# A change to a kernel

A Trainium2 kernel in raw Bass. Each change is traced through the code before it is run; then its result is given, and at the end why.

## The inputs

The reference program's inputs, by name, type and shape:

~~~text
L0_attn_x: float32 [8, 512, 128]
L0_attn_Wq: float32 [128, 128]
L0_attn_bq: float32 [128]
L0_attn_Wk: float32 [128, 128]
L0_attn_bk: float32 [128]
L0_attn_Wv: float32 [128, 128]
L0_attn_bv: float32 [128]
L0_attn_Wo: float32 [128, 128]
L0_attn_bo: float32 [128]
L0_attn_head_mask: float32 [16]
L0_ffn_Wfc_s: float32 [128, 512]
L0_ffn_bfc_s: float32 [512]
L0_ffn_Wproj_s: float32 [512, 128]
L0_ffn_bproj_s: float32 [128]
L0_ffn_Wr: float32 [128, 8]
L0_ffn_Wfc: float32 [8, 128, 512]
L0_ffn_bfc: float32 [8, 512]
L0_ffn_Wproj: float32 [8, 512, 128]
L0_ffn_bproj: float32 [8, 128]
~~~

## The kernel

This version passes the check below. Parts that the changes do not touch are left out, as marked.

~~~python
import struct
import concourse.bass as bass
from concourse import mybir
from contextlib import ExitStack
B, S, C = 8, 512, 128
H, D = 16, 8
J = 4
HG = H // J
P = 128
NT = S // P
PARTS = 3
PR = PARTS * D
# ... lines 13 to 16 left out
E, F = 8, 512
NE = E + 1
FC = F // P
EPS = 1e-5
TWO_MINUS_ONES = struct.unpack("f", struct.pack("I", 0xBF80BF80))[0]
NG = B * HG
K2 = 2
NC = NT * K2
TR = 128
TH = TR // P
TILES = K2 * B * S // TR + E - 1
REGION = B * S + TR
ROW = C + 1
DEEP = 4
EARLY = 4
RING = 8
TABLE = -(-TILES // RING) * RING
# ... lines 34 to 36 left out
def block_kernel(nc, x, WqT, WkT, WvT, WoT, bq, bk, bv, bo, head_mask, W1, b1, W2, b2, Wr, ident, iota8,
                 tri, region_at, row_ids, dump_ids, thresholds, tri8, tile_ids, tile_slots, region_row, out):
    f32, bf16, u32 = mybir.dt.float32, mybir.dt.bfloat16, mybir.dt.uint32
# ... lines 40 to 45 left out
    with ctx:
        def sb(name, shape, dt=f32):
            return ctx.enter_context(nc.sbuf_tensor(name, shape, dt))
        def sem(name):
            return ctx.enter_context(nc.semaphore(name))
        wq_sb, wk_sb, wv_sb = sb("wq_sb", [P, C]), sb("wk_sb", [P, C]), sb("wv_sb", [P, C])
        wo_sb = sb("wo_sb", [P, C])
        bq_sb, bk_sb = sb("bq_sb", [P, 1]), sb("bk_sb", [P, 1])
        bv_sb, bo_sb = sb("bv_sb", [P, C]), sb("bo_sb", [P, C])
        mask_sb = sb("mask_sb", [P, 1])
        w1_sb, b1_sb = sb("w1_sb", [P, NE, F]), sb("b1_sb", [P, NE, FC])
        w2_sb = sb("w2_sb", [P, NE, FC, C])
        b2_sb = sb("b2_sb", [P, NE, C])
        wr_sb = sb("wr_sb", [P, E])
        id_sb, id_bf = sb("id_sb", [P, P]), sb("id_bf", [P, P], bf16)
        iota_sb = sb("iota_sb", [P, E])
        neg_half, e_const = sb("neg_half", [P, B * NT]), sb("e_const", [P, B * NT])
        x_sb = sb("x_sb", [P, B * NT, C])
        stats = sb("stats", [P, B * NT, 6])
        mean, mean_d = sb("mean", [P, B * NT]), sb("mean_d", [P, B * NT])
        dev, mean_d2 = sb("dev", [P, B * NT]), sb("mean_d2", [P, B * NT])
        quarter, mean_d2q = sb("quarter", [P, NT]), sb("mean_d2q", [P, NT])
        neg_mean, neg_shift = sb("neg_mean", [P, NT]), sb("neg_shift", [P, NT])
        var_eps, rstd = sb("var_eps", [P, B * NT]), sb("rstd", [P, B * NT])
        xn = sb("xn", [P, 2, NT, C])
# ... lines 71 to 77 stand in the diff
        v_op = sb("v_op", [P, HG, NT, J, 32])
        mx = sb("mx", [P, 2, J * NT])
        mx_parts = sb("mx_parts", [P, P], bf16)
        mxT = sb("mxT", [SHIFTS * J * NT, 2, P], bf16)
        probs = sb("probs", [P, NT, J, S])
        o_t = sb("o_t", [P, S // 32, 32])
        o_rec = sb("o_rec", [P, S // 32, 2])
        o_all = sb("o_all", [P, S // 32, HG, D])
        o_sb = sb("o_sb", [P, S])
        logits, top8 = sb("logits", [P, NT, E]), sb("top8", [P, NT, 8])
# ... lines 88 to 90 left out
        l_diff, l_exp = sb("l_diff", [P, B * NT]), sb("l_exp", [P, B * NT])
        l_sum, top_p = sb("l_sum", [P, B * NT]), sb("top_p", [P, K2, B * NT])
        ids_sb = sb("ids_sb", [P, B * NT, K2], u32)
# ... lines 94 to 102 left out
        slot_u = sb("slot_u", [P, NC], u32)
# ... lines 104 to 113 left out
        parts = probs.rearrange("p i j s -> p (i j s)").bitcast(bf16)[:, 0:DEEP * 2 * PARTS * S]
        parts = parts.rearrange("p (u w k s) -> p u w k s", u=DEEP, w=2, k=PARTS)
        at = [0]
        def place(rows, *shape):
            n, lo = 1, at[0]
            for d in shape:
# ... lines 120 to 126 stand in the diff
        past_n = place(1, TABLE, E).rearrange("p (t e) -> p t e", t=TABLE)
        yT_tile = xn.rearrange("p a n c -> p (a n c)")[:, 0:2 * TR].rearrange("p (a t) -> p a t", a=2)
        r_tile = rest.rearrange("p a w s -> p (a w s)")[:, 0:TQ * TH * C].rearrange("p (a h c) -> p a h c", a=TQ, h=TH)
        w1_cur = qk32.rearrange("p a w f -> p (a w) f")
        w2_cur = [op.rearrange("p j s -> p (j s)").bitcast(f32)[:, F * n:F * (n + 1)].rearrange("p (c n) -> p c n", c=FC)
                  for op in k_op[0:TQ // 2] for n in range(2)]
        hid = probs[:, 0:2, :, :]
        hid_tile = probs[:, 0, :, :].rearrange("p c s -> p (c s)")[:, 0:2 * FC * TR].rearrange("p (a c t) -> p a c t", a=2, c=FC)
        r_at = [probs[:, 2:4, :, :].rearrange("p x y s -> p (x y s)")[:, NT * K2 * C * n:NT * K2 * C * (n + 1)] for n in range(B // 2)]
        r_at += [op.rearrange("p j s -> p (j s)").bitcast(f32) for op in q_op]
        r_seq = [at.rearrange("p (n k c) -> p n k c", n=NT, k=K2) for at in r_at]
        y_tile = probs[:, 2, :, :].rearrange("p y s -> p (y s)")[:, 0:RING * TH * ROW].rearrange("p (u h c) -> p u h c", u=RING, h=TH)
        ps = ctx.enter_context(nc.psum_tensor("ps", [P, 8, 512], f32))
        s_w1st, s_wom = sem("first_weights_loaded"), sem("wo_masked")
# ... lines 141 to 146 stand in the diff
        s_qk32, s_hi, s_rest = sem("qk32_ready"), sem("first_parts_ready"), sem("rest_ready")
        s_mid, s_lo, s_v, s_scr = sem("second_parts_ready"), sem("third_parts_ready"), sem("v_stored"), [sem(f"scratch_stored{u}") for u in range(DEEP)]
        s_ld = [sem(f"qk_op_loaded{g}") for g in range(HG)]
        s_sh = [sem(f"shift_rows_loaded{g}") for g in range(HG)]
        s_sa, s_max = sem("row_scores_in_psum"), sem("row_maxima_taken")
        s_ms, s_msp, s_mxTp, s_mxT = sem("max_split_steps"), sem("max_parts_ready"), sem("mxT_in_psum"), sem("mxT_ready")
        s_sb, s_exp = sem("key_scores_in_psum"), sem("probs_ready")
        s_vop, s_pv = sem("v_op_ready"), sem("pv_key_tiles_done")
        s_ot, s_orec, s_onrm, s_o = sem("o_transposed"), sem("o_reciprocal"), sem("o_normalised"), sem("o_ready")
        s_xbo, s_ap, s_x2 = sem("x_plus_bias"), sem("attention_projected"), sem("x2_ready")
        s_y, s_yTp, s_yT = sem("y_rows_ready"), sem("yT_in_psum"), sem("yT_ready")
        s_lgp, s_rt, s_gd, s_ge = sem("logits_in_psum"), sem("router_steps"), sem("logit_differences"), sem("logit_exps")
        s_fillrows, s_sl, s_yn, s_bn = sem("filling_rows_set"), sem("slot_sums"), sem("y_ready"), sem("ln2_begun")
        s_l2, s_scale, s_nb = sem("ln2_steps"), sem("ln2_scales_ready"), sem("ln2_normalising")
        s_lgc, s_ch, s_rkc = sem("logits_copied"), sem("experts_chosen"), sem("ranks_copied")
        s_sum, s_at = sem("count_folds"), sem("slot_folds")
        s_rk, s_slot, s_tab = sem("ranks_in_psum"), sem("slots_ready"), sem("table_steps")
        s_put, s_fill, s_route = sem("slots_written"), sem("filling_written"), sem("routing_constants")
        s_up, s_gelu, s_dn, s_mix = sem("shared_up_in_psum"), sem("shared_hidden_ready"), sem("shared_down_in_psum"), sem("shared_added")
        s_yl = [sem(f"y_tile_loaded{u}") for u in range(RING)]
        s_tT, s_tyT, s_tup, s_th = sem("tile_T_in_psum"), sem("tile_yT_ready"), sem("tile_up_in_psum"), sem("tile_hidden_ready")
        s_tdn, s_w1c, s_w2c, s_rid = sem("tile_down_in_psum"), sem("tile_w1_ready"), sem("tile_w2_ready"), sem("tile_row_ids")
        s_rt2, s_res = sem("tile_result_ready"), [sem(f"results_written{u}") for u in range(TQ)]
        s_rl, s_gate, s_b2s, s_fin = [sem(f"results_loaded{u}") for u in range(B)], sem("gate_steps"), sem("shared_bias_added"), sem("combined")
        s_partp, s_finp = sem("pool_combine_steps"), sem("combined_by_pool")
        s_part, s_cn, s_cntp = sem("first_choice_added"), sem("slot_steps"), sem("counts_in_psum")
        s_go, s_out = sem("scatter_steps"), sem("stored")
        def wait(eng, s, n):
            if not (isinstance(n, int) and n <= 0):
                eng.wait_ge(s, n)
# ... lines 177 to 187 left out
        N_WFFN = 2 * NE + 2
# ... lines 189 to 192 left out
        UP0, DN0 = 0, 4
        BK_TT, BK_TU, BK_TD = 0, 2, 6
        BK_S, BK_A, BK_O, BK_M = 0, 2, 6, 7
# ... lines 196 to 203 left out
        R, Q = 4, 2
        def e_tile(b, i):
            return b * NT + i
        def key_banks(b, hg):
            return J if isinstance(b, int) and b == B - 1 and hg >= HG - 2 else 2
        N_MAT = 4
        L2 = 9
        N_PAD = 5 + HG
        HALF_OUT = 16
        QUARTERS = [slice(32 * c, 32 * c + 32) for c in range(P // 32)]
        N_PADS, N_TAB = 2, N_MAT + 13
        BY_DVE = tuple(b for b in range(B) if b not in BY_POOL)
        ORDER = [("shared" if c == "s" else "routed", int(b)) for c, b in "r0 s4 r1 r4 s5 r5 r6 s6 r7 s7".split()]
        block = ctx.enter_context(nc.Block())
        @block.sync
        def _(sp):
            by_tile = x.rearrange("(n p) c -> p n c", p=P)
            first, others = TILE_PARTS
            sp.dma_start(x_sb[:, first, :], by_tile[:, first, :]).then_inc(s_x[0], 16)
            for dst, src in ((id_sb, ident), (wq_sb, WqT), (wk_sb, WkT)):
                sp.dma_start(dst[:, :], src).then_inc(s_w1st, 16)
            for dst, src in ((bq_sb, bq), (bk_sb, bk)):
                sp.dma_start(dst[:, :], src.rearrange("(c o) -> c o", o=1)).then_inc(s_w1st, 16)
            sp.dma_start(wv_sb[:, :], WvT).then_inc(s_w1st, 16)
            sp.dma_start(x_sb[:, others, :], by_tile[:, others, :]).then_inc(s_x[1], 16)
# ... lines 229 to 233 left out
            for j in range(J):
                src = WoT.rearrange("(g j d) n -> j g d n", g=HG, j=J)[j]
                sp.dma_start(wo_sb[32 * j:32 * j + 32, :], src).then_inc(s_wo, 16)
# ... lines 237 to 239 left out
            sp.dma_start(ids_sb[:, :, :], row_ids.rearrange("(n p) k -> p n k", p=P)).then_inc(s_route, 16)
# ... lines 241 to 345 left out
        def _(pool):
# ... lines 347 to 349 left out
            def ln1_rstd(n):
                some = slice(2 * NT * n, 2 * NT * (n + 1))
# ... lines 352 to 390 left out
            def ln2_scales(b):
                some, n = slice(0, NT), b * L2
                even, odd = stats[:, some, 0:3], stats[:, some, 3:6]
                pool.wait_ge(s_st, (B // 2) * 7 + b + 1)
                wait(pool, s_yn, b)
                nc.gpsimd.tensor_tensor(mean_d[:, some], even[:, :, 1], odd[:, :, 1], ALU.subtract).then_inc(s_l2, 1)
                nc.gpsimd.tensor_tensor(mean[:, some], even[:, :, 1], odd[:, :, 1], ALU.add).then_inc(s_l2, 1)
                nc.gpsimd.tensor_tensor(dev[:, some], even[:, :, 2], odd[:, :, 2], ALU.add).then_inc(s_l2, 1)
                pool.wait_ge(s_l2, n + 3)
                nc.gpsimd.tensor_tensor(mean_d2[:, some], mean_d[:, some], mean_d[:, some], ALU.mult).then_inc(s_l2, 1)
                nc.gpsimd.tensor_scalar(neg_mean[:, :], mean[:, some], -0.5, None, ALU.mult).then_inc(s_l2, 1)
                nc.gpsimd.tensor_scalar(dev[:, some], dev[:, some], 1.0 / C, EPS, ALU.mult, ALU.add).then_inc(s_l2, 1)
                pool.wait_ge(s_l2, n + 6)
                nc.gpsimd.tensor_tensor(mean_d2q[:, :], mean_d2[:, some], quarter[:, :], ALU.mult).then_inc(s_l2, 1)
                pool.wait_ge(s_l2, n + 7)
                nc.gpsimd.tensor_tensor(var_eps[:, some], mean_d2q[:, :], dev[:, some], ALU.add).then_inc(s_l2, 1)
                pool.wait_ge(s_l2, n + 8)
                nc.gpsimd.tensor_tensor(rstd[:, some], var_eps[:, some], neg_half[:, some], ALU.pow).then_inc(s_l2, 1)
                pool.wait_ge(s_l2, n + 9)
# ... lines 410 to 419 stand in the diff
                m = mx[:, g % 2, :]
                pool.wait_ge(s_max, (g + 1) * (J * NT // 2))
                wait(pool, s_mxTp, g)
                nc.gpsimd.tensor_copy(mx_parts[:, 0:J * NT], m).then_inc(s_ms, 1)
# ... lines 424 to 431 stand in the diff
                pool.wait_ge(s_apc, b + 1)
                sl = x_sb[:, b * NT:(b + 1) * NT, :]
                nc.gpsimd.tensor_tensor(sl, sl, projected[:, :].rearrange("p (n c) -> p n c", c=C), ALU.add).then_inc(s_x2, 1)
            def count_rows(b):
                pool.wait_ge(s_ch, b + 1)
                nc.gpsimd.tensor_tensor(sum4[:, :, :], chosen[:, 0:NC // 2, :], chosen[:, NC // 2:NC, :], ALU.add).then_inc(s_sum, 1)
                nc.gpsimd.tensor_tensor(l_diff[:, b * NT:(b + 1) * NT], top8[:, :, 1], top8[:, :, 0], ALU.subtract).then_inc(s_gd, 1)
                pool.wait_ge(s_sum, 2 * b + 1)
                nc.gpsimd.tensor_tensor(sum2[:, :, :], sum4[:, 0:2, :], sum4[:, 2:4, :], ALU.add).then_inc(s_sum, 1)
                pool.wait_ge(s_sum, 2 * b + 2)
                pool.wait_ge(s_cn, (b + 1) * Q)
                nc.gpsimd.tensor_tensor(seq_n[:, :], sum2[:, 0, :], sum2[:, 1, :], ALU.add).then_inc(s_cn, 1)
            def find_slots(b):
                pool.wait_ge(s_cn, (b + 1) * Q + 1)
                pool.wait_ge(s_rk, b + 1)
                nc.gpsimd.tensor_tensor(run_bf[:, :], run_bf[:, :], seq_n[:, :], ALU.add).then_inc(s_cn, 1)
                pool.wait_ge(s_rkc, b + 1)
                nc.gpsimd.tensor_tensor(at_f[:, :, :], at_f[:, :, :], chosen[:, :, :], ALU.mult).then_inc(s_at, 1)
                pool.wait_ge(s_at, 4 * b + 1)
                nc.gpsimd.tensor_tensor(at4[:, :, :], at_f[:, :, 0:E // 2], at_f[:, :, E // 2:E], ALU.add).then_inc(s_at, 1)
                pool.wait_ge(s_at, 4 * b + 2)
                nc.gpsimd.tensor_tensor(at2[:, :, :], at4[:, :, 0:2], at4[:, :, 2:4], ALU.add).then_inc(s_at, 1)
                pool.wait_ge(s_at, 4 * b + 3)
                nc.gpsimd.tensor_tensor(slot_f[:, :], at2[:, :, 0], at2[:, :, 1], ALU.add).then_inc(s_at, 1)
                pool.wait_ge(s_at, 4 * b + 4)
                nc.gpsimd.tensor_copy(slot_u[:, :], slot_f[:, :]).then_inc(s_slot, 1)
            def put_rows(b, i, k):
                if i == 0 and k == 0:
                    pool.wait_ge(s_y, b + 1)
# ... lines 461 to 467 stand in the diff
            pool.wait_ge(s_wo, 16 * J)
            pool.wait_ge(s_w, 16 * N_W)
            nc.gpsimd.tensor_scalar(wo_sb[:, :], wo_sb[:, :], mask_sb[:, 0:1], None, ALU.mult).then_inc(s_wom, 1)
            pool.wait_ge(s_xn, B)
            with pool.Fori(0, B) as b:
                sl = x_sb[:, bass.ds(b * NT, NT), :]
                nc.gpsimd.tensor_tensor(sl, sl, bo_sb[:, :].unsqueeze(1).to_broadcast([P, NT, C]), ALU.add).then_inc(s_xbo, 1)
            pool.wait_ge(s_route, 16 * N_ROUTE)
            nc.gpsimd.tensor_copy(fill_sb[:, :, :, C:ROW].bitcast(u32), dump_sb[:, 0:E, :, :]).then_inc(s_fillrows, 1)
# ... lines 477 to 479 left out
            def gather_and_route(b):
                g, last = b * HG, b == B - 1
                max_split(g + 1)
                for n in range(NC):
                    if n == NC // 2:
# ... lines 485 to 487 left out
                    if n == NC - 1 and b > 0:
                        residual(b - 1)
                    if b > 1:
# ... lines 491 to 496 stand in the diff
                    y_row_ids(b - 1)
                if not last:
# ... lines 499 to 501 left out
                if b > 0:
                    count_rows(b - 1)
                    find_slots(b - 1)
# ... lines 505 to 511 stand in the diff
            pool.wait_ge(s_gd, B)
            nc.gpsimd.tensor_tensor(l_exp[:, :], e_const[:, :], l_diff[:, :], ALU.pow).then_inc(s_ge, 1)
            def put_results(t, v):
                pool.wait_ge(s_rt2, t + 1)
                pool.sem_inc(s_go, 1)
# ... lines 517 to 525 left out
            pool.wait_ge(s_mix, EARLY)
            for n, b in enumerate(BY_POOL):
                some, r = slice(NT * b, NT * (b + 1)), r_seq[b]
                gates = top_p[:, :, some].rearrange("p k n -> p n k").unsqueeze(3).to_broadcast([P, NT, K2, C])
                pool.wait_ge(s_rl[b], 16)
                nc.gpsimd.tensor_tensor(r, r, gates, ALU.mult).then_inc(s_partp, 1)
                pool.wait_ge(s_partp, 2 * n + 1)
                nc.gpsimd.tensor_tensor(r[:, :, 0, :], r[:, :, 0, :], r[:, :, 1, :], ALU.add).then_inc(s_partp, 1)
                pool.wait_ge(s_partp, 2 * n + 2)
                nc.gpsimd.tensor_tensor(x_sb[:, some, :], x_sb[:, some, :], r[:, :, 0, :], ALU.add).then_inc(s_finp, 1)
        @block.scalar
        def _(act):
            act.wait_ge(s_w1st, 16 * N_W1ST)
            def copy_xnT(b, par):
                act.wait_ge(s_xnTp, b + 1)
                wait(act, s_vp, b - 1)
                nc.scalar.activation(xnT[:, par, :], ps[:, par, :], ACT.Copy).then_inc(s_xnT, 1)
            def first_parts(b, par, u, it):
                for w, (ready, bias) in enumerate(((s_qp, bq_sb), (s_kp, bk_sb))):
                    act.wait_ge(ready, b + 1)
                    wait(act, s_rest, 2 * (b - 2) + w + 1)
                    nc.scalar.activation(qk32[:, par, w, :], ps[:, 2 + 2 * w + par, :], ACT.Identity,
                                         bias=bias[:, 0:1]).then_inc(s_qk32, 1)
                    act.wait_ge(s_qk32, 2 * b + w + 1)
                    wait(act, s_scr[u], it * (16 * N_SCR))
                    nc.scalar.activation(parts[:, u, w, 0, :], qk32[:, par, w, :], ACT.Copy).then_inc(s_hi, 1)
            def second_parts(b, par, u):
                for w in range(2):
                    act.wait_ge(s_rest, 2 * b + w + 1)
                    nc.scalar.activation(parts[:, u, w, 1, :], rest[:, par, w, :], ACT.Copy).then_inc(s_mid, 1)
            def split(b, par, u, it):
                first_parts(b, par, u, it)
                if b + 1 in XNT_ACT:
                    copy_xnT(b + 1, 1 - par)
                if not (isinstance(b, int) and b == 0):
                    second_parts(b - 1, 1 - par, (u - 1) % DEEP)
            for u in range(DEEP):
                split(u, u % 2, u, 0)
            for u in range(DEEP):
                split(B - DEEP + u, u % 2, u, 1)
            second_parts(B - 1, 1, DEEP - 1)
# ... lines 567 to 578 stand in the diff
                act.wait_ge(s_vop, (b + 1) * HG)
                nc.scalar.activation(yT[:, b, :], ps[:, BK_M, :], ACT.Copy).then_inc(s_yT, 1)
            def copy_logits(b):
                act.wait_ge(s_lgp, b + 1)
                wait(act, s_rt, b * R)
                nc.scalar.activation(logits[:, :, :], ps[:, BK_M, 0:NT * E].rearrange("p (n e) -> p n e", e=E), ACT.Copy).then_inc(s_lgc, 1)
            def copy_ranks(b):
                act.wait_ge(s_rk, b + 1)
                wait(act, s_slot, b)
                nc.scalar.activation(at_f[:, :, :], ps[:, BK_M, 0:NC * E].rearrange("p (c e) -> p c e", e=E), ACT.Copy).then_inc(s_rkc, 1)
            def copy_projection(b):
                act.wait_ge(s_ap, b + 1)
                wait(act, s_x2, b)
                nc.scalar.activation(projected[:, :], ps[:, BK_M, :], ACT.Copy).then_inc(s_apc, 1)
            def max_out(b, hg):
# ... lines 594 to 599 left out
                nc.scalar.activation(mxT[:, hg % 2, :], ps[0:SHIFTS * J * NT, BK_M, 0:P], ACT.Copy).then_inc(s_mxT, 1)
            max_out(0, 0)
            def exps(b):
                first, last_b = isinstance(b, int) and b == 0, isinstance(b, int) and b == B - 1
                for hg in range(HG):
                    g = b * HG + hg
                    for i in range(NT):
                        wait(act, s_pv, (g - 1) * NT + i + 1)
                        for j in range(J):
# ... lines 609 to 621 left out
                                copy_yT(b - 1)
                            if step == LOGITS_STEP and not first:
                                copy_logits(b - 1)
# ... lines 625 to 647 stand in the diff
                for c in range(FC):
                    if c % 2 == 0:
                        act.wait_ge(s_tup, t * (FC // 2) + c // 2 + 1)
                    if c == 0:
                        wait(act, s_tdn, t - 1)
                    nc.scalar.activation(hid_tile[:, par, c, :], ps[:, BK_TU + 2 * par + c // 2, TR * (c % 2):TR * (c % 2 + 1)],
                                         ACT.Gelu_apprx_tanh, bias=b1_cur[:, v, c:c + 1]).then_inc(s_th, 1)
# ... lines 655 to 665 left out
        def _(dve):
            nc.vector.memset(mx_parts[:, :], 0.0).then_inc(s_idbf, 1)
            def moments(some, steps, at, part):
                even, odd = stats[:, some, 0:3], stats[:, some, 3:6]
                if part == 0:
                    dve.wait_ge(steps, at)
                    nc.vector.tensor_tensor(mean_d[:, some], even[:, :, 1], odd[:, :, 1], ALU.subtract).then_inc(steps, 1)
                    nc.vector.tensor_tensor(mean[:, some], even[:, :, 1], odd[:, :, 1], ALU.add).then_inc(steps, 1)
                    nc.vector.tensor_tensor(dev[:, some], even[:, :, 2], odd[:, :, 2], ALU.add).then_inc(steps, 1)
                elif part == 1:
                    dve.wait_ge(steps, at + 3)
                    nc.vector.tensor_tensor(mean_d2[:, some], mean_d[:, some], mean_d[:, some], ALU.mult).then_inc(steps, 1)
                    nc.vector.tensor_scalar(mean[:, some], mean[:, some], 0.5, None, ALU.mult).then_inc(steps, 1)
                    nc.vector.tensor_scalar(dev[:, some], dev[:, some], 1.0 / C, EPS, ALU.mult, ALU.add).then_inc(steps, 1)
                else:
                    dve.wait_ge(steps, at + 6)
                    nc.vector.scalar_tensor_tensor(out=var_eps[:, some], in0=mean_d2[:, some], scalar=0.25, in1=dev[:, some],
                                                   op0=ALU.mult, op1=ALU.add).then_inc(s_ve, 1)
            def ln1(n):
                some = slice(2 * NT * n, 2 * NT * (n + 1))
# ... lines 686 to 689 left out
                last.then_inc(s_st, 1)
# ... lines 691 to 738 left out
            def out_norm(b, pair, step):
# ... lines 740 to 748 left out
                elif step == 2:
# ... lines 750 to 752 left out
                    nc.vector.tensor_tensor(o_all[:, :, 2 * pair:2 * pair + 2, :], both[:, :, :, 1:1 + D],
                                            o_rec[:, :, :].unsqueeze(3).to_broadcast([P, S // 32, 2, D]),
                                            ALU.mult).then_inc(s_onrm, 1)
                elif pair == 1:
                    dve.wait_ge(s_onrm, n + 1)
                    wait(dve, s_ap, b)
                    nc.vector.transpose(o_sb[:, :], o_all[:, :, :, :].rearrange("p a g d -> p (a g d)")).then_inc(s_o, 1)
            def residual(b):
# ... lines 761 to 763 left out
                nc.vector.tensor_tensor(sl, ps[:, BK_M, :].rearrange("p (n c) -> p n c", c=C), sl, ALU.add).then_inc(s_x2, 1)
            def ln2_stats(b, half):
                if half == 0:
                    dve.wait_ge(s_x2, b + 1)
                    dve.sem_inc(s_bn, 1)
                for i in range(NT // 2 * half, NT // 2 * (half + 1)):
                    last = nc.vector.bn_stats(stats[:, i, :], x_sb[:, e_tile(b, i), :])
                if half == 1:
                    last.then_inc(s_st, 1)
            def copy_logits(b):
                dve.wait_ge(s_lgp, b + 1)
                nc.vector.tensor_copy(logits[:, :, :], ps[:, BK_M, 0:NT * E].rearrange("p (n e) -> p n e", e=E)).then_inc(s_lgc, 1)
            def router_step(b, step):
                half = slice(NT // 2 * (step % 2), NT // 2 * (step % 2 + 1))
                if step < 2:
                    if step == 0:
                        dve.wait_ge(s_lgc, b + 1)
                        wait(dve, s_gd, b)
                    dve.sem_inc(s_bn, 1)
# ... lines 783 to 790 left out
                else:
# ... lines 792 to 794 left out
                    nc.vector.tensor_tensor(chosen[:, :, :].rearrange("p (n k) e -> p n k e", k=K2),
                                            iota_sb[:, :].unsqueeze(1).unsqueeze(1).to_broadcast([P, NT, K2, E]),
                                            top_i[:, :, 0:K2].unsqueeze(3).to_broadcast([P, NT, K2, E]),
                                            ALU.is_equal).then_inc(s_ch, 1)
            def slot_step(b, step):
                if step == 0:
                    dve.wait_ge(s_rk, b + 1)
                    nc.vector.tensor_tensor(at_f[:, :, :], ps[:, BK_M, 0:NC * E].rearrange("p (c e) -> p c e", e=E),
# ... lines 803 to 808 stand in the diff
                if step == 0:
                    dve.wait_ge(s_ch, b + 1)
                    dve.wait_ge(s_cn, (b + 1) * Q)
                    nc.vector.reduce_sum(seq_n[:, :], chosen[:, :, :].rearrange("p c e -> p e c"), AX.X).then_inc(s_cn, 1)
                else:
                    dve.wait_ge(s_cn, (b + 1) * Q + 1)
                    dve.wait_ge(s_sl, 1)
                    nc.vector.tensor_tensor(run_bf[:, :], run_bf[:, :], seq_n[:, :], ALU.add).then_inc(s_cn, 1)
# ... lines 817 to 821 left out
            nc.vector.tensor_copy(tri_bf[:, :], tri_f[:, :]).then_inc(s_tab, 1)
            nc.vector.tensor_copy(reg_bf[:, :], reg_f[:, :]).then_inc(s_tab, 1)
            nc.vector.memset(ones_bf[:, :], 1.0).then_inc(s_tab, 1)
            nc.vector.memset(tab_e[:, :], 0).then_inc(s_tab, 1)
            nc.vector.memset(run_bf[:, :], 0.0).then_inc(s_cn, Q)
            dve.wait_ge(s_tab, N_MAT)
# ... lines 828 to 844 left out
                                router_step(b - 1, ROUTER_PAIRS.index(p))
            sequences(attend)
# ... lines 847 to 867 stand in the diff
            n_thr = B * S // TR
            dve.wait_ge(s_cntp, 1)
            step(1, nc.vector.tensor_copy(cnt[:, :], ps[0:1, BK_M, 0:E]))
            step(2, nc.vector.tensor_tensor(pad_row[:, :], cnt[:, :], regr_sb[:, :], ALU.add))
            step(3, nc.vector.tensor_tensor(over[:, :, :], cnt[:, :].unsqueeze(2).to_broadcast([1, E, n_thr]),
                                            thr_sb[:, :].unsqueeze(1).to_broadcast([1, E, n_thr]), ALU.is_gt))
# ... lines 874 to 876 left out
            step(7, nc.vector.tensor_tensor(past[:, :, :], tid_sb[:, :].unsqueeze(2).to_broadcast([1, TABLE, E]),
                                            tile_end[:, :].unsqueeze(1).to_broadcast([1, TABLE, E]), ALU.is_ge))
            nc.vector.reduce_sum(t_exp[:, :], past[:, :, :], AX.X).then_inc(s_tab, 1)
            step(9, nc.vector.tensor_tensor(past_n[:, :, :], past[:, :, :], n_tiles[:, :].unsqueeze(1).to_broadcast([1, TABLE, E]), ALU.mult))
            nc.vector.tensor_scalar(tab_e[:, 1:1 + TABLE], t_exp[:, :], float(E - 1), None, ALU.min).then_inc(s_tab, 1)
            step(11, nc.vector.reduce_sum(t_first[:, :], past_n[:, :, :], AX.X))
            step(12, nc.vector.scalar_tensor_tensor(out=t_row[:, :], in0=t_first[:, :], scalar=-float(TR), in1=tslot_sb[:, :],
# ... lines 884 to 894 stand in the diff
                dve.load(expert_regs[half], tab_e[0:1, bass.ds(it * RING + HALF * half, HALF + AHEAD)])
            def expert(u, tile):
                return dve.snap(expert_regs[u // HALF][u % HALF + tile + 1], min_val=0, max_val=E - 1)
            def copy_w1(v, e):
                nc.vector.tensor_copy(w1_cur[:, v, :], w1_sb[:, e, :])
                nc.vector.tensor_copy(b1_cur[:, v, :], b1_sb[:, e, :]).then_inc(s_w1c, 1)
            def copy_w2(v, e):
                nc.vector.tensor_copy(w2_cur[v], w2_sb[:, e, :, :]).then_inc(s_w2c, 1)
            def tile_yT(t, par):
                dve.wait_ge(s_tT, t + 1)
                wait(dve, s_tup, (t - 1) * (FC // 2))
                nc.vector.tensor_copy(yT_tile[:, par, :], ps[:, BK_TT + par, 0:TR]).then_inc(s_tyT, 1)
            def tile_result(t, v, before, u, e):
                wait(dve, s_res[v], before * (16 * TH))
                nc.vector.tensor_copy(row_id[:, v, :], y_tile[:, u, :, C].bitcast(u32)).then_inc(s_rid, 1)
                dve.wait_ge(s_tdn, t + 1)
                nc.vector.tensor_tensor(r_tile[:, v, :, :], ps[:, BK_TD + v % 2, 0:TH * C].rearrange("p (h c) -> p h c", c=C),
                                        b2_sb[:, bass.ds(e, 1), :].to_broadcast([P, TH, C]), ALU.add).then_inc(s_rt2, 1)
            def tile_step(it, u):
# ... lines 914 to 922 left out
                if left > 4:
                    dve.wait_ge(s_th, (t + 1) * FC)
# ... lines 925 to 929 left out
            load_half(0, 0)
            for v in range(TQ):
# ... lines 932 to 939 stand in the diff
                for u in range(RING):
                    tile_step(it, u)
            for t in range(TABLE - RING, TILES):
                tile_step(TABLE // RING - 1, t % RING)
# ... lines 944 to 946 left out
            nc.vector.tensor_scalar(l_sum[:, :], l_exp[:, :], 1.0, None, ALU.add).then_inc(s_gate, 1)
# ... lines 948 to 950 left out
            nc.vector.tensor_tensor(top_p[:, 1, :], l_exp[:, :], top_p[:, 0, :], ALU.mult).then_inc(s_gate, 1)
            dve.wait_ge(s_gate, 3)
            def combine(b, n):
                if b < EARLY or ORDER.index(("shared", b)) < ORDER.index(("routed", b)):
                    dve.wait_ge(s_mix, b + 1)
# ... lines 956 to 972 left out
        def _(pe):
# ... lines 974 to 980 left out
            def project(b, par):
                pe.wait_ge(s_xnT, b + 1)
                wait(pe, s_qk32, 2 * (b - 1))
                nc.tensor.matmul(ps[:, 2 + par, :], wq_sb[:, :], xnT[:, par, :], start=True, stop=True).then_inc(s_qp, 1)
                nc.tensor.matmul(ps[:, 4 + par, :], wk_sb[:, :], xnT[:, par, :], start=True, stop=True).then_inc(s_kp, 1)
# ... lines 986 to 1044 left out
            def max_rows(b, hg):
# ... lines 1046 to 1054 left out
                nc.tensor.matmul(ps[0:SHIFTS * J * NT, BK_M, 0:P], mx_parts[:, 0:SHIFTS * J * NT], id_bf[:, :],
                                 start=True, stop=True).then_inc(s_mxTp, 1)
            def project_out(b, i):
                if i == 0:
                    pe.wait_ge(s_wom, 1)
                    pe.wait_ge(s_o, b + 1)
                    last_b = isinstance(b, int) and b == B - 1
# ... lines 1062 to 1068 stand in the diff
                    last.then_inc(s_ap, 1)
            def transpose_y(b):
# ... lines 1071 to 1081 stand in the diff
                for i in range(NT):
                    last = nc.tensor.matmul(ps[:, BK_M, E * i:E * (i + 1)], yT[:, b, P * i:P * (i + 1)], wr_sb[:, :],
                                            start=True, stop=True)
# ... lines 1085 to 1109 left out
            pe.wait_ge(s_tab, N_MAT)
# ... lines 1111 to 1140 left out
                            if hg == 3 and s == RANKS_AT:
                                ranks(b - 1)
            sequences(attend)
# ... lines 1144 to 1186 stand in the diff
                pe.wait_ge(s_yl[u % RING], (it + u // RING + 1) * 16)
                wait(pe, s_tyT, t - 1)
                for h in range(TH):
                    last = nc.tensor.transpose(ps[:, BK_TT + par, P * h:P * (h + 1)], y_tile[:, u % RING, h, 0:C], id_sb[:, :])
                last.then_inc(s_tT, 1)
            def tile_up(t, v):
                par = v % 2
                pe.wait_ge(s_tyT, t + 1)
                pe.wait_ge(s_w1c, t + 1)
                for c in range(FC):
                    if c % 2 == 0:
                        wait(pe, s_th, (t - 2) * FC + c + 2)
# ... lines 1199 to 1202 left out
            def tile_down(t, v):
                par = v % 2
                pe.wait_ge(s_w2c, t + 1)
                pe.wait_ge(s_th, (t + 1) * FC)
                wait(pe, s_rt2, t - 1)
                for h in range(TH):
                    for c in range(FC):
                        last = nc.tensor.matmul(ps[:, BK_TD + par, C * h:C * (h + 1)], hid_tile[:, par, c, P * h:P * (h + 1)],
                                                w2_cur[v][:, c, :], start=(c == 0), stop=(c == FC - 1))
                last.then_inc(s_tdn, 1)
            def tile_step(it, u):
                t = it * RING + u
                left = TILES - t if isinstance(t, int) else TILES
                if left > 1:
                    tile_up(t + 1, (u + 1) % TQ)
# ... lines 1218 to 1226 stand in the diff
                for u in range(RING):
                    tile_step(it, u)
            for t in range(TABLE - RING, TILES):
                tile_step(TABLE // RING - 1, t % RING)
            pe.wait_ge(s_th, TILES * FC)
            pe.wait_ge(s_tyT, TILES)
            up(EARLY)
# ... lines 1234 to 1276 left out
~~~

## The check

Each version is built for the chip and then run in the instruction-level simulator with its race detector on. The run must end, and the outputs must be finite and agree with the reference within bounds. A version can fail by a data race, a semaphore race, a deadlock, NaN or inf, wrong values, a read of memory that it has not written, or a refusal by the build. The simulator fills memory that was never written with NaN and refuses most reads of bytes that still belong to an earlier tile. The race detector takes semaphore waits and drains, with what follows from them, as order. Queue order serves between TensorE's matmuls and transposes, except in the row-tile case below; on another engine it does not order a compute instruction's write after an earlier compute instruction's read, whatever the distance. It also counts as data races, when nothing orders them, two engines on one PSUM bank and 32-partition quadrant, reads included; two matmuls from different row tiles of one tiling mode into one bank and quadrant; and two Pool instructions in which different Q7 cores both read or both write the same 16 partitions, the cores being counted from each operand's start partition. A wait on an engine's compute instruction covers its earlier compute instructions. Most reads of SBUF or PSUM bytes last written under another tensor's name are refused, padding included.

## Change 1, to the kernel above

~~~diff
--- before.py
+++ after.py
@@ -71,7 +71,8 @@
         xnT = sb("xnT", [P, 2, S])
         qk32 = sb("qk32", [P, 2, 2, S])
         rest = sb("rest", [P, 2, 2, S])
-        route_sb = sb("route_sb", [P, NT * K2 * ROW + E * B * S // TR + E * E + K2 * TABLE * E])
+        warm = sb("warm", [P, 1])
+        route_sb = sb("route_sb", [P, 2 * NT * K2 * ROW + E * B * S // TR + E * E + K2 * TABLE * E])
         v_all = sb("v_all", [P, B, NT, C])
         q_op = [sb(f"q_op{g}", [P, J, S], bf16) for g in range(HG)]
         k_op = [sb(f"k_op{g}", [P, J, S], bf16) for g in range(HG)]
@@ -120,7 +121,7 @@
                 n *= d
             at[0] = lo + n
             return route_sb[0:rows, lo:lo + n]
-        y2 = place(P, NT, K2, ROW).rearrange("p (n k c) -> p n k c", n=NT, k=K2)
+        y2s = [place(P, NT, K2, ROW).rearrange("p (n k c) -> p n k c", n=NT, k=K2) for _ in range(2)]
         over = place(1, E, B * S // TR).rearrange("p (e n) -> p e n", e=E)
         upto = place(1, E, E).rearrange("p (e n) -> p e n", e=E)
         past = place(1, TABLE, E).rearrange("p (t e) -> p t e", t=TABLE)
@@ -141,6 +142,7 @@
         s_apc = sem("projection_copied")
         s_wo, s_x, s_w, s_wffn = sem("wo_loaded"), [sem("x_loaded0"), sem("x_loaded1")], sem("weights_loaded"), sem("ffn_weights_loaded")
         s_const, s_idbf, s_pad = sem("constants_set"), sem("id_bf_set"), sem("padding_set")
+        s_last, s_ynv = sem("last_ln2_steps"), sem("y_ready_by_vector")
         s_st, s_ve, s_rstd = sem("ln_steps"), sem("ln_var_eps"), sem("ln_rstd")
         s_xn, s_xnTp, s_xnT = sem("xn_ready"), sem("xnT_in_psum"), sem("xnT_ready")
         s_qp, s_kp, s_vp = sem("q_in_psum"), sem("k_in_psum"), sem("v_in_psum")
@@ -410,10 +412,10 @@
                 nc.gpsimd.tensor_tensor(neg_shift[:, :], neg_mean[:, :], rstd[:, some], ALU.mult).then_inc(s_scale, 1)
             def normalise_y(b):
                 pool.wait_ge(s_scale, b + 1)
-                wait(pool, s_put, b * (16 * NC))
-                wait(pool, s_yTp, b)
+                wait(pool, s_put, (b - 1) * (16 * NC))
+                wait(pool, s_yTp, b - 1)
                 for i in range(NT):
-                    last = nc.gpsimd.tensor_scalar(y2[:, i, :, 0:C], x_sb[:, e_tile(b, i), :].unsqueeze(1).to_broadcast([P, K2, C]),
+                    last = nc.gpsimd.tensor_scalar(y2s[b % 2][:, i, :, 0:C], x_sb[:, e_tile(b, i), :].unsqueeze(1).to_broadcast([P, K2, C]),
                                                    rstd[:, i:i + 1], neg_shift[:, i:i + 1], ALU.mult, ALU.add)
                 last.then_inc(s_yn, 1)
             def max_split(g):
@@ -424,8 +426,8 @@
                 pool.wait_ge(s_ms, g + 1)
                 nc.gpsimd.tensor_tensor(mx_parts[:, J * NT:2 * J * NT], m, mx_parts[:, 0:J * NT], ALU.subtract).then_inc(s_msp, 1)
             def y_row_ids(b):
-                wait(pool, s_put, b * (16 * NC))
-                nc.gpsimd.tensor_copy(y2[:, :, :, C].bitcast(u32), ids_sb[:, NT * b:NT * (b + 1), :]).then_inc(s_y, 1)
+                wait(pool, s_put, (b - 1) * (16 * NC))
+                nc.gpsimd.tensor_copy(y2s[b % 2][:, :, :, C].bitcast(u32), ids_sb[:, NT * b:NT * (b + 1), :]).then_inc(s_y, 1)
             def residual(b):
                 if b == 0:
                     pool.wait_ge(s_xbo, B)
@@ -461,7 +463,11 @@
                     pool.wait_ge(s_slot, b + 1)
                     pool.sem_inc(s_go, 1)
                 nc.gpsimd.indirect_dma_start(slots, bass.IndirectOffsetOnAxis(slot_u[:, K2 * i + k:K2 * i + k + 1], 0),
-                                             y2[:, i, k, :], None).then_inc(s_put, 16)
+                                             y2s[b % 2][:, i, k, :], None).then_inc(s_put, 16)
+            def fold_bias():
+                pool.wait_ge(s_wffn, 16 * N_WFFN)
+                nc.gpsimd.tensor_tensor(b2_sb[:, 0:E, :], b2_sb[:, 0:E, :], b2_sb[:, E:E + 1, :].to_broadcast([P, E, C]),
+                                        ALU.add).then_inc(s_b2s, 1)
             gather_v(0, 0)
             gather_v(0, 1)
             max_split(0)
@@ -491,6 +497,8 @@
                         route_step(b, n)
                 gather_v(b, 3)
                 max_split(g + 3)
+                if b == 1:
+                    fold_bias()
                 if b > 0:
                     ln2_scales(b - 1)
                     normalise_y(b - 1)
@@ -505,7 +513,6 @@
             sequences(gather_and_route)
             for n in range(NC):
                 put_rows(B - 2, n // K2, n % K2)
-            ln2_scales(B - 1)
             y_row_ids(B - 1)
             for n in range(NC):
                 put_rows(B - 1, n // K2, n % K2)
@@ -567,12 +574,11 @@
             def ln2_normalise(b, i):
                 if i == 0:
                     act.wait_ge(s_scale, b + 1)
-                    wait(act, s_put, b * (16 * NC))
-                    wait(act, s_yTp, b)
-                    act.sem_inc(s_nb, 1)
-                last = nc.scalar.activation(y2[:, i, :, 0:C], x_sb[:, e_tile(b, i), :].unsqueeze(1).to_broadcast([P, K2, C]),
+                    wait(act, s_put, (b - 1) * (16 * NC))
+                    wait(act, s_yTp, b - 1)
+                last = nc.scalar.activation(y2s[b % 2][:, i, :, 0:C], x_sb[:, e_tile(b, i), :].unsqueeze(1).to_broadcast([P, K2, C]),
                                             ACT.Identity, bias=neg_shift[:, i:i + 1], scale=rstd[:, i:i + 1])
-                if i == NT - 1:
+                if i == NT // 2 - 1:
                     last.then_inc(s_yn, 1)
             def copy_yT(b):
                 act.wait_ge(s_yTp, b + 1)
@@ -625,23 +631,29 @@
                             if step == RANKS_STEP and not first:
                                 copy_ranks(b - 1)
             sequences(exps)
+            nc.scalar.activation(warm[:, :], bq_sb[:, :], ACT.Gelu_apprx_tanh)
             act.wait_ge(s_wffn, 16 * N_WFFN)
             act.wait_ge(s_pv, NG * NT)
+            def gelu(b, c):
+                act.wait_ge(s_up, b * FC + c + 1)
+                if c == 0:
+                    wait(act, s_dn, b - 1)
+                nc.scalar.activation(hid[:, b % 2, c, :], ps[:, UP0 + c, :], ACT.Gelu_apprx_tanh,
+                                     bias=b1_sb[:, E, c:c + 1]).then_inc(s_gelu, 1)
             def gelus(b):
-                par = b % 2
                 for c in range(FC):
-                    act.wait_ge(s_up, b * FC + c + 1)
-                    if c == 0:
-                        wait(act, s_dn, b - 1)
-                    nc.scalar.activation(hid[:, par, c, :], ps[:, UP0 + c, :], ACT.Gelu_apprx_tanh,
-                                         bias=b1_sb[:, E, c:c + 1]).then_inc(s_gelu, 1)
+                    gelu(b, c)
             gelus(0)
-            for i in range(NT):
+            gelu(1, 0)
+            gelu(1, 1)
+            for i in range(NT // 2):
                 ln2_normalise(B - 1, i)
+            gelu(1, 2)
+            gelu(1, 3)
             copy_yT(B - 1)
-            for b in range(1, EARLY):
+            for b in range(2, EARLY):
                 gelus(b)
-            act.wait_ge(s_dn, EARLY)
+            act.wait_ge(s_dn, EARLY - 1)
             def tile_gelus(t, v):
                 par = v % 2
                 act.wait_ge(s_w1c, t + 1)
@@ -803,6 +815,7 @@
                                             chosen[:, :, :], ALU.mult).then_inc(s_sl, 1)
                 else:
                     dve.wait_ge(s_sl, 1)
+                    dve.wait_ge(s_put, b * (16 * NC))
                     with nc.allow_low_precision(reason="whole numbers, one of them not zero"):
                         nc.vector.reduce_sum(slot_u[:, :], at_f[:, :, :], AX.X).then_inc(s_slot, 1)
             def count_step(b, step):
@@ -847,21 +860,52 @@
             for step in range(4):
                 out_norm(B - 1, 1, step)
             residual(B - 1)
+            def last_scales():
+                some = slice(0, NT)
+                even, odd = stats[:, some, 0:3], stats[:, some, 3:6]
+                dve.wait_ge(s_st, (B // 2) * 7 + B)
+                dve.wait_ge(s_yn, B - 1)
+                nc.vector.tensor_tensor(mean_d[:, some], even[:, :, 1], odd[:, :, 1], ALU.subtract).then_inc(s_last, 1)
+                nc.vector.tensor_tensor(mean[:, some], even[:, :, 1], odd[:, :, 1], ALU.add).then_inc(s_last, 1)
+                nc.vector.tensor_tensor(dev[:, some], even[:, :, 2], odd[:, :, 2], ALU.add).then_inc(s_last, 1)
+                dve.wait_ge(s_last, 1)
+                nc.vector.tensor_tensor(mean_d2[:, some], mean_d[:, some], mean_d[:, some], ALU.mult).then_inc(s_last, 1)
+                dve.wait_ge(s_last, 3)
+                nc.vector.tensor_scalar(dev[:, some], dev[:, some], 1.0 / C, EPS, ALU.mult, ALU.add).then_inc(s_last, 1)
+                nc.vector.tensor_scalar(neg_mean[:, :], mean[:, some], -0.5, None, ALU.mult).then_inc(s_last, 1)
+                dve.wait_ge(s_last, 5)
+                nc.vector.scalar_tensor_tensor(out=var_eps[:, some], in0=mean_d2[:, some], scalar=0.25, in1=dev[:, some],
+                                               op0=ALU.mult, op1=ALU.add).then_inc(s_last, 1)
+                dve.wait_ge(s_last, 7)
+                nc.vector.tensor_tensor(rstd[:, some], var_eps[:, some], neg_half[:, some], ALU.mult).then_inc(s_last, 1)
+                dve.wait_ge(s_last, 8)
+                nc.vector.tensor_tensor(neg_shift[:, :], neg_mean[:, :], rstd[:, some], ALU.mult).then_inc(s_scale, 1)
+            def last_normalise(i):
+                if i == NT // 2:
+                    dve.wait_ge(s_scale, B)
+                    dve.wait_ge(s_put, (B - 2) * (16 * NC))
+                    dve.wait_ge(s_yTp, B - 2)
+                last = nc.vector.tensor_scalar(y2s[(B - 1) % 2][:, i, :, 0:C], x_sb[:, e_tile(B - 1, i), :].unsqueeze(1).to_broadcast([P, K2, C]),
+                                               rstd[:, i:i + 1], neg_shift[:, i:i + 1], ALU.mult, ALU.add)
+                if i == NT - 1:
+                    last.then_inc(s_ynv, 1)
             for half in range(2):
                 ln2_stats(B - 1, half)
+            last_scales()
+            for i in range(NT // 2, NT):
+                last_normalise(i)
             copy_logits(B - 1)
             for step in range(5):
                 router_step(B - 1, step)
-            nc.vector.tensor_tensor(l_diff[:, (B - 1) * NT:B * NT], top8[:, :, 1], top8[:, :, 0], ALU.subtract).then_inc(s_gd, 1)
             def add_shared(b):
                 dve.wait_ge(s_dn, b + 1)
                 sl = x_sb[:, NT * b:NT * (b + 1), :]
                 nc.vector.tensor_tensor(sl, ps[:, DN0 + b % 2, :].rearrange("p (n c) -> p n c", c=C), sl, ALU.add).then_inc(s_mix, 1)
-            add_shared(0)
             count_step(B - 1, 0)
             slot_step(B - 1, 0)
+            slot_step(B - 1, 1)
             count_step(B - 1, 1)
-            slot_step(B - 1, 1)
+            nc.vector.tensor_tensor(l_diff[:, (B - 1) * NT:B * NT], top8[:, :, 1], top8[:, :, 0], ALU.subtract).then_inc(s_gd, 1)
             def step(n, instruction):
                 instruction.then_inc(s_tab, 1)
                 dve.wait_ge(s_tab, N_MAT + n)
@@ -884,11 +928,7 @@
                                                     op0=ALU.mult, op1=ALU.add))
             step(13, nc.vector.scalar_tensor_tensor(out=tab_row[:, :], in0=t_exp[:, :], scalar=float(REGION), in1=t_row[:, :],
                                                     op0=ALU.mult, op1=ALU.add))
-            dve.wait_ge(s_mix, 1)
-            nc.vector.tensor_tensor(x_sb[:, :, :], x_sb[:, :, :], b2_sb[:, E:E + 1, :].to_broadcast([P, B * NT, C]), ALU.add).then_inc(s_b2s, 1)
-            dve.wait_ge(s_b2s, 1)
-            for b in range(1, EARLY):
-                add_shared(b)
+            add_shared(0)
             HALF = RING // 2
             expert_regs = [[dve.alloc_register(f"expert{half}_{n}") for n in range(HALF + AHEAD)] for half in range(2)]
             def load_half(it, half):
@@ -932,8 +972,12 @@
                 copy_w1(v, expert(0, v))
                 if v < 3:
                     copy_w2(v, expert(0, v))
-                if v < 2:
-                    tile_yT(v, v)
+            for b in range(1, EARLY - 1):
+                add_shared(b)
+            for v in range(2):
+                tile_yT(v, v)
+            add_shared(EARLY - 1)
+            dve.wait_ge(s_b2s, 1)
             for u in range(RING):
                 tile_step(0, u)
             with dve.Fori(1, TABLE // RING - 1) as it:
@@ -1062,7 +1106,9 @@
                     pe.wait_ge(s_mxT, NG if last_b else (b + 1) * HG + 2)
                     if last_b:
                         pe.wait_ge(s_rkc, B - 1)
-                for c in QUARTERS:
+                if isinstance(b, int) and b == B - 1:
+                    last = nc.tensor.matmul(ps[:, BK_M, C * i:C * (i + 1)], o_sb[:, P * i:P * (i + 1)], wo_sb[:, :], start=True, stop=True)
+                for c in () if isinstance(b, int) and b == B - 1 else QUARTERS:
                     last = nc.tensor.matmul(ps[c, BK_M, C * i:C * (i + 1)], o_sb[:, P * i + c.start:P * i + c.stop], wo_sb[:, :],
                                             start=True, stop=True)
                 if i == NT - 1:
@@ -1071,11 +1117,12 @@
                 pe.wait_ge(s_yn, b + 1)
                 last_b = isinstance(b, int) and b == B - 1
                 if last_b:
+                    pe.wait_ge(s_ynv, 1)
                     pe.wait_ge(s_x2, B)
                 else:
                     pe.wait_ge(s_mxT, (b + 2) * HG)
                 for i in range(NT):
-                    last = nc.tensor.transpose(ps[:, BK_M, P * i:P * (i + 1)], y2[:, i, 0, 0:C], id_sb[:, :])
+                    last = nc.tensor.transpose(ps[:, BK_M, P * i:P * (i + 1)], y2s[b % 2][:, i, 0, 0:C], id_sb[:, :])
                 last.then_inc(s_yTp, 1)
             def router(b):
                 pe.wait_ge(s_yT, b + 1)
@@ -1144,43 +1191,44 @@
             for k in range(2 * NT):
                 if PV_SLOTS[(HG - 1) % 2][k] >= J * NT:
                     pv(B - 1, HG - 1, k // 2, k % 2)
-            for i in range(NT):
-                project_out(B - 1, i)
             pe.wait_ge(s_wffn, 16 * N_WFFN)
             pe.wait_ge(s_exp, NG * J * NT)
             pe.wait_ge(s_max, NG * J * NT // 2)
-            def up(b):
-                for c in range(FC):
+            def up(b, chunks=range(FC)):
+                for c in chunks:
                     wait(pe, s_gelu, (b - 1) * FC + c + 1)
                     if c == 0:
                         pe.wait_ge(s_yT, b + 1)
                     nc.tensor.matmul(ps[:, UP0 + c, :], w1_sb[:, E, P * c:P * (c + 1)], yT[:, b, :],
                                      start=True, stop=True).then_inc(s_up, 1)
-            def down(b):
-                pe.wait_ge(s_gelu, (b + 1) * FC)
-                wait(pe, s_mix, b - 1)
-                for i in range(NT):
+            def down(b, tiles=range(NT)):
+                if 0 in tiles:
+                    pe.wait_ge(s_gelu, (b + 1) * FC)
+                    wait(pe, s_mix, b - 1)
+                for i in tiles:
                     for c in range(FC):
                         last = nc.tensor.matmul(ps[:, DN0 + b % 2, C * i:C * (i + 1)], hid[:, b % 2, c, P * i:P * (i + 1)],
                                                 w2_sb[:, E, c, :], start=(c == 0), stop=(c == FC - 1))
-                last.then_inc(s_dn, 1)
-            up(0)
+                if NT - 1 in tiles:
+                    last.then_inc(s_dn, 1)
+            up(0, range(FC - 1))
+            for i in range(NT):
+                project_out(B - 1, i)
+            up(0, (FC - 1,))
             up(1)
             transpose_y(B - 1)
-            down(0)
+            down(0, (0,))
             router(B - 1)
-            up(2)
+            down(0, (1, 2))
             ranks(B - 1)
+            down(0, (3,))
             pe.wait_ge(s_cn, (B + 1) * Q)
             nc.tensor.matmul(ps[:, BK_M, 0:E], ones_bf[:, :], run_bf[:, :], start=True, stop=True).then_inc(s_cntp, 1)
+            up(2)
             down(1)
-            for b in range(2, EARLY):
-                if b + 1 < EARLY:
-                    up(b + 1)
-                down(b)
-            pe.wait_ge(s_gelu, EARLY * FC)
-            pe.wait_ge(s_mix, EARLY)
-            pe.wait_ge(s_tab, N_MAT + 1)
+            for b in range(3, EARLY):
+                up(b)
+                down(b - 1)
             def tile_T(it, u):
                 t = it * RING + u
                 par = u % 2
@@ -1218,9 +1266,13 @@
                 if left > 2:
                     tile_T(it, u + 2)
                 tile_down(t, u % TQ)
+            pe.wait_ge(s_gelu, EARLY * FC)
             tile_T(0, 0)
             tile_T(0, 1)
+            down(EARLY - 1)
+            pe.wait_ge(s_tab, N_MAT + 1)
             tile_up(0, 0)
+            pe.wait_ge(s_mix, EARLY)
             for u in range(RING):
                 tile_step(0, u)
             with pe.Fori(1, TABLE // RING - 1) as it:
~~~

### Trace

1. The diff, hunk by hunk.
- Buffers: `warm` [P,1]; `route_sb` gains NT*K2*ROW = 4*2*129 = 1032 floats, and `y2` becomes the pair `y2s`.
- Semaphores: `s_last`, `s_ynv`.
- Pool: `normalise_y`, `y_row_ids` and `put_rows` use `y2s[b % 2]`, and the waits of the first two move back one sequence. `fold_bias` in round 1 changes `b2_sb`. The last `ln2_scales` goes.
- ScalarE: `ln2_normalise` covers only tiles 0 and 1 of sequence 7 and drops `s_nb`; a warm-up Gelu is added; the gelus are reordered; the `s_dn` wait falls to EARLY-1.
- VectorE: `slot_step` gains an `s_put` wait. `last_scales` and `last_normalise` are new. The slot and count steps swap, `l_diff` moves later, the bias add on `x_sb` goes, and the `add_shared` calls move.
- TensorE: `project_out` of sequence 7 uses one full matmul per tile. `transpose_y` waits for `s_ynv`. `up` and `down` are split and interleaved in banks 0-5, with bank 7 shared by projection, transposes, router, ranks and counts. `down(EARLY-1)` and two waits move.

2. `route_sb`. `place` takes 2*1032 for the two `y2s`, 8*32 for `over`, 64 for `upto`, and TABLE*E each for `past` and `past_n`. The formula `2 * NT * K2 * ROW + E * B * S // TR + E * E + K2 * TABLE * E` is the same sum. Growth is 4128 bytes per partition plus `warm`; the total cannot be formed from the printed lines.

3. Does double buffering let a write hit a live `y2s`? Sequence 2 writes buffer 0, last used by sequence 0. The wait is `(b - 1) * (16 * NC)` = 128, the count of all 8 puts of sequence 0, and `s_yTp` 1 covers its transposes. At b = 7 the wait is 6*128 = 768, the count of sequences 0 to 5, and buffer 1 was last used by 5. The same counts stand in `ln2_normalise` and `last_normalise`. The counts fit, if no later put is in flight with these on `s_put`.

4. Are all four tiles of sequence 7 written before they are read? ScalarE writes tiles 0 and 1 and raises `s_yn` to 8; VectorE writes 2 and 3 and raises `s_ynv` to 1. `transpose_y(7)` waits for both. The puts wait for `s_slot` 8, which follows slots, ranks, chosen experts, logits and that transpose. Ordered.

5. `slot_u`. VectorE's write now waits `dve.wait_ge(s_put, b * (16 * NC))` = 896, so the puts of sequence 6 have finished. In Pool's `find_slots(b)`, the old `normalise_y(b)` wait covered the puts of b-1; the new one covers only b-2. Does `tensor_copy(slot_u...)` overwrite offsets of puts still in flight? The puts are Pool instructions, and software descriptors are computed by the Q7 cores, as the Trainium skill's DMA page states, so offsets are consumed while descriptors are generated. `pool.wait_ge(s_at, 4 * b + 4)` waits on a later Pool instruction and covers earlier ones under the check. Whether the detector holds the offset read until the DMA completes is not settled by these lines. This stays a possible race, not a certain one.

6. `fold_bias`. It waits for all FFN loads, then adds row E into rows 0 to 7; input and output start at the same partition and are SBUF. `top_p` is 1/(1+l_exp) for the first choice if the unseen line is the reciprocal that the next line implies, and l_exp times that for the second, so the gates sum to 1 and the shared bias arrives once per token. VectorE waits `s_b2s` 1 before the first `tile_result`. Closed on that reading.

7. Deadlock among the reordered pieces. TensorE issues up(0) chunks 0-2, projection, chunk 3, up(1), then the transpose. ScalarE needs `s_up` 6 before its half of the normalising and `s_up` 8 after it; up(1) needs `s_gelu` 1 to 4 and `s_yT` 2, raised before these pieces. No cycle. Counts: `count_step(7,1)` waits `s_sl`, set by `slot_step(7,0)`, and raises `s_cn` for TensorE's count matmul. `slot_step(7,1)` before it waits for puts of sequence 6, which Pool issues without needing VectorE's new slots. VectorE then runs the table and `add_shared(0)`. down(2) needs `s_mix` 1, and down(3) needs 2, met by `add_shared(1)`. `tile_yT(0)` and `(1)` need tile_T, issued before down(3). `add_shared(3)` needs down(3). All are reached. Any waiter on the dropped `s_nb` would be in lines left out; none is printed.

8. PSUM. tile_T writes banks 0 and 1 after `s_gelu` 16, so the gelu reads have ended. tile_up(0) uses banks 2 and 3. tile_up(1) uses 4 and 5, after `s_mix` 4, when both down banks have been read. Bank 7 as `BK_TD + 1` follows `s_tab` N_MAT+1, after the `cnt` copy. `hid_tile` lies in `probs[:, 0]`, which down(2) reads, and ScalarE waits `s_dn` 3; down(3) reads `probs[:, 1]`. Closed. The partial `down(0, ...)` calls each finish their own start/stop groups. The Gelu into `warm` reads `bq_sb`, covered by `s_w1st`.

9. `last_scales`, ordering. It waits `s_st` 28 + 8 = 36 and `s_yn` 7. `s_last` reaches 3 after the sums, 4 with `mean_d2`, 5 with `dev`, 6 with `neg_mean`, 7 with `var_eps`, 8 with `rstd`; every read follows its wait. `s_scale` has 7 from Pool and the eighth from VectorE, ordered through `s_yn` 7. No race here.

10. `last_scales`, arithmetic. `var_eps` = 0.25*mean_d2 + dev is the variance plus EPS, agreeing with Pool's `quarter` form. Pool then computes `nc.gpsimd.tensor_tensor(rstd[:, some], var_eps[:, some], neg_half[:, some], ALU.pow)`. The new line is `nc.vector.tensor_tensor(rstd[:, some], var_eps[:, some], neg_half[:, some], ALU.mult)`. Could `neg_half` hold something that makes the product right? It is one tile of constants by name, used as the exponent by Pool for sequences 0 to 6, so it is -0.5, and no line here rewrites it. The product is -0.5*(var+EPS), not (var+EPS)^-0.5: for a variance of 1 it gives -0.5 in place of 1, and the sign is wrong for every row.

11. Consequence. `neg_shift` uses that `rstd`, and both halves of sequence 7 are normalised by it. `y` of the last sequence comes out negated and misscaled, which alters its logits, expert choice, gates, shared hidden units and routed results. All values stay finite, indices remain valid expert and slot numbers, and the counts stay consistent, so the run ends.

12. Weighing. The certain fault is step 10: 512 output rows are computed from a wrong reciprocal deviation on every schedule. The `slot_u` overwrite in step 5 is only possible, and would be reported earlier if the detector charged the offset read to the DMA. No printed line shows a hang, a bad operand or an unwritten read. The forecast is finite but wrong values in the last sequence.

Verdict before the run: it gives wrong values (chance of passing: 3 in 100).

### Result

The version failed with a data race.

~~~text
RaceCondition: Single-core race (core 0)
WRITE(slot_u) without proper synchronization with prior op READ(slot_u) that updates slots_written to 16, but this WRITE only waited on slots_written >= 0.
Prior Instruction I-1010 :  PL DMACopy out=[dt.float32@slots_set:[[129, 34816], [1, 129]]] in=[dt.float32@route_sb_set:[[3536, 128], [1, 129]], dt.uint32@slot_u_set:[[8, 128], [1, 1]], R[Pool_last_index_1008]] queue=qPoolDynamic mode=Copy oob_is_err=True cce_op=AluOpType.bypass single_packet=False ant_dge_precooked=False  update:S[slots_written]+=16
Current Instruction I-1107 :  PL TensorCopy wait:S[slot_folds]>=8 out=[dt.uint32@slot_u_set:[[8, 128], [1, 8]]] in=[dt.float32@slot_f_set:[[8, 128], [1, 8]]]  update:S[slots_ready]++1
~~~

## Trying a fix

Step 5 found this as possible: I-1107 is the `tensor_copy(slot_u...)` of `find_slots(1)` (`slot_folds` 8), I-1010 the first put of sequence 0, and `slots_written` had only been waited for to 0. Pool needs `b * (16 * NC)` before it. Step 10's `ALU.mult` is the next fault and is mended too.

~~~diff
--- before.py
+++ after.py
@@ -457,4 +457,5 @@
                 nc.gpsimd.tensor_tensor(slot_f[:, :], at2[:, :, 0], at2[:, :, 1], ALU.add).then_inc(s_at, 1)
                 pool.wait_ge(s_at, 4 * b + 4)
+                wait(pool, s_put, b * (16 * NC))
                 nc.gpsimd.tensor_copy(slot_u[:, :], slot_f[:, :]).then_inc(s_slot, 1)
             def put_rows(b, i, k):
@@ -878,5 +879,5 @@
                                                op0=ALU.mult, op1=ALU.add).then_inc(s_last, 1)
                 dve.wait_ge(s_last, 7)
-                nc.vector.tensor_tensor(rstd[:, some], var_eps[:, some], neg_half[:, some], ALU.mult).then_inc(s_last, 1)
+                nc.vector.tensor_scalar(rstd[:, some], var_eps[:, some], -0.5, None, ALU.pow).then_inc(s_last, 1)
                 dve.wait_ge(s_last, 8)
                 nc.vector.tensor_tensor(neg_shift[:, :], neg_mean[:, :], rstd[:, some], ALU.mult).then_inc(s_scale, 1)
~~~

Every put of sequences 0 to b-1 is issued before `find_slots(b)` reaches the wait, so it can be met, and `slot_u` is rewritten only after they end. It also orders later puts behind the counts that `normalise_y` awaits, while both `y2s` buffers stay. The power restores the reciprocal deviation without a new tensor operand. Risks are a refusal of `ALU.pow` on VectorE, which no printed line uses, and a fault in left-out lines; passing is likelier. Chance of passing: 80 in 100.

The patched version was refused by the build.

~~~text
DOES NOT COMPILE: (TensorScalarPtr: I-4656)Source Kernel "kernel:"File "kernel.py",line 881 [INTERNAL_ERROR] [NCC_IXCG864] ISA check failed
 6# 0x0000556189BA459B in bin/walrus_driver
[cut]
~~~

### A second try, on top of the first

The first try's race is not reported in this refusal, but its second edit was wrong: the build stops at I-4656, a TensorScalarPtr at line 881. With the one line added above it, that is the new `rstd` line in `last_scales`, so the ISA check refuses `ALU.pow` in that VectorE form. The power is still required, because the original `ALU.mult` gives -0.5*(var+EPS). The printed powers are on Pool, as `tensor_tensor` with `neg_half`. Pool has to wait for the seven VectorE steps in `s_last`, form `rstd` and raise the eighth, for which VectorE already waits before `neg_shift`. Placed after the puts of sequence 6, where `ln2_scales(B - 1)` stood, one instruction goes back to Pool; all other scale steps stay on VectorE. The `s_put` wait remains.

~~~diff
--- before.py
+++ after.py
@@ -515,4 +515,6 @@
             for n in range(NC):
                 put_rows(B - 2, n // K2, n % K2)
+            pool.wait_ge(s_last, 7)
+            nc.gpsimd.tensor_tensor(rstd[:, 0:NT], var_eps[:, 0:NT], neg_half[:, 0:NT], ALU.pow).then_inc(s_last, 1)
             y_row_ids(B - 1)
             for n in range(NC):
@@ -878,6 +880,4 @@
                 nc.vector.scalar_tensor_tensor(out=var_eps[:, some], in0=mean_d2[:, some], scalar=0.25, in1=dev[:, some],
                                                op0=ALU.mult, op1=ALU.add).then_inc(s_last, 1)
-                dve.wait_ge(s_last, 7)
-                nc.vector.tensor_scalar(rstd[:, some], var_eps[:, some], -0.5, None, ALU.pow).then_inc(s_last, 1)
                 dve.wait_ge(s_last, 8)
                 nc.vector.tensor_tensor(neg_shift[:, :], neg_mean[:, :], rstd[:, some], ALU.mult).then_inc(s_scale, 1)
~~~

The operands and engine match the power in `ln2_scales`. VectorE waits for `s_yn` 7 before raising `s_last`, so Pool's write of `rstd` follows its readers in sequence 6, and the eighth increment orders `neg_shift` after it. Pool issues the sequence 6 puts without needing the last scales, so no cycle forms. The remaining risk is a fault that the earlier race and the refusal hid, perhaps in left-out lines; it weighs less than the closed counts. Chance of passing: 86 in 100.

The patched version passed the check.

The run passed with both edits, so it confirms them together; neither was run alone, and the patched version was not run on a chip. The wait and the power on Pool cure the faults. VectorE now waits for one Pool instruction that stands after the sequence 6 puts. That the puts of sequences 0 to 5 are issued before the waits added in `find_slots` rests on left-out lines; the passing run bears it out. In the second try, "so the ISA check refuses `ALU.pow` in that VectorE form" is an inference: the message names the instruction and the line, not the operation. "The printed powers are on Pool, as `tensor_tensor` with `neg_half`" is too wide: `l_exp` uses `e_const` and `l_diff`.

## Why change 1 failed

Before the change, `normalise_y(b)` and `y_row_ids(b)` waited for all puts up to b-1, and the single `slot_u` relied on that. The rule comes from the message: a DMA's read of its offsets counts as open until its semaphore update. The Trainium skill's DMA page says that Q7 cores generate these descriptors; the harm on a chip is unclear. The refused build suggests that VectorE's `tensor_scalar` does not take `ALU.pow`, since the printed lines of that form with `ALU.mult` stand in the version that was built and passed.

The trace in hindsight. Step 5 found the pair, noting that "the new one covers only b-2". It then downgraded it to possible by assuming that offsets are consumed during descriptor generation, and by applying to the puts' DMAs the check's rule that a wait on an engine's compute instruction covers its earlier compute instructions. The printed put signals completion only through `.then_inc(s_put, 16)`, and between a DMA and a compute instruction the check takes only waits and drains, with what follows from them, as order. The same change added `dve.wait_ge(s_put, b * (16 * NC))` before VectorE's write of the same `slot_u`. Following Pool by hand up to `find_slots(1)` would have shown that no wait for the puts of sequence 0 is left before Pool's write.

Step 12 therefore ranked wrongly: this race comes in sequence 1, long before sequence 7. The `ALU.mult` fault of step 10 stands in the printed code, but no run showed its result. The patched version lacks it: Pool computes that `rstd` with `ALU.pow`, and VectorE waits for `s_last` 8.

To carry over. When double buffering lets a completion wait be lowered, list every still-single buffer those DMAs read, index operands included, and check that its next write is still ordered after those DMAs complete.
